# A change to a kernel

A Trainium2 kernel in raw Bass for eight cores. Each change is traced through the code before it is run; then its result is given, and at the end why.

## The inputs

The reference program's inputs, by name, type and shape, before any split over the cores:

~~~text
L0_attn_x: float32 [4, 4096, 1024]
L0_attn_A_ssm: float32 [1024, 16]
L0_attn_B_ssm: float32 [1024, 16]
L0_attn_C_ssm: float32 [1024, 16]
L0_attn_D_ssm: float32 [1024]
L0_attn_scale1: float32 [1024]
L0_attn_scale2: float32 [1024]
L0_attn_w1: float32 [1024, 4096]
L0_attn_b1: float32 [4096]
L0_attn_w2: float32 [4096, 1024]
L0_attn_b2: float32 [1024]
L0_ffn_g_shared: float32 [1024]
L0_ffn_W1_s: float32 [2, 1024, 4096]
L0_ffn_b1_s: float32 [2, 4096]
L0_ffn_W2_s: float32 [2, 4096, 1024]
L0_ffn_b2_s: float32 [2, 1024]
L0_ffn_g_routed: float32 [1024]
L0_ffn_W1_r: float32 [8, 1024, 4096]
L0_ffn_b1_r: float32 [8, 4096]
L0_ffn_W2_r: float32 [8, 4096, 1024]
L0_ffn_b2_r: float32 [8, 1024]
L0_ffn_centroids: float32 [1024, 8]
~~~

## The kernel

This version passes the check below. Parts that the changes do not touch are left out, as marked.

~~~python
import contextlib
import numpy as np
import ml_dtypes
import concourse.bass as bass
import concourse.mybir as mybir
from concourse.bass_utils import run_bass_kernel_spmd
F32 = mybir.dt.float32
BF16 = mybir.dt.bfloat16
AF = mybir.ActivationFunctionType
ALU = mybir.AluOpType
AX = mybir.AxisListType
D = 1024
G = 8
NS = 16
HID = 4096
NH = HID // 128
NER, NES = 8, 2
EPS_LN = 1e-5
EPS_RMS = 1e-6
EPS_FFN = 1.1920929e-7
TT = 512
# ... lines 22 to 24 left out
NI = len(SLOTS)
T0 = [sum(SLOTS[:i]) for i in range(NI + 1)]
NPT = T0[NI]
BT = 512
NSLOT = 8
# ... lines 30 to 32 left out
CB = 64
NG4 = 32
def build_program(NT=4):
    TC = NT * TT
    NC = TC // CL
    NTG = TC // 128
    nc = bass.Bass("TRN2", target_bir_lowering=False)
    dr = {}
    def din(name, shape, dt=F32):
        dr[name] = nc.dram_tensor(name, list(shape), dt, kind="ExternalInput")
# ... lines 43 to 81 left out
    xs_d = nc.dram_tensor("xs_d", [NPT * 128, D], BF16, kind="Internal")
# ... lines 83 to 88 left out
    with es:
        def sbt(name, shape, dt=F32):
            return es.enter_context(nc.sbuf_tensor(name, list(shape), dt))
        def sem(name):
            return es.enter_context(nc.semaphore(name))
        XB = sbt("XB", (128, 2 * G * TC))
        BIG = XB[:, 0:G * TC]
        XR = XB[:, G * TC:2 * G * TC]
        MXS = sbt("MXS", (128, 8192))
        SCR = sbt("SCR", (128, 9536))
        COEF = sbt("COEF", (128, 320))
        IDXH = sbt("IDXH", (128, NI * 8))
        BIA = sbt("BIA", (128, (1 + NES) * NH))
        B1T = sbt("B1T", (128, 2 * NH))
        B2ROW = sbt("B2ROW", (128, D))
        CENT = sbt("CENT", (128, G * NER))
        IOT = sbt("IOT", (128, 96))
        IDE = sbt("IDE", (128, 128))
        IDB = sbt("IDB", (128, 128), BF16)
# ... lines 108 to 110 left out
        ps = [es.enter_context(nc.psum_tensor(f"ps{i}", [128, TT], F32))
# ... lines 112 to 115 left out
        st_z = [sem(f"st_z{i}") for i in range(4)]
        ld_zx = sem("ld_zx")
        ld_b2a = sem("ld_b2a")
        ld_ring = [sem(f"ld_ring{i}") for i in range(NSLOT)]
        ld_b2s = sem("ld_b2s")
        zero_xs = sem("zero_xs")
# ... lines 122 to 129 left out
        dve_done = sem("dve_done")
        AT = {}
# ... lines 132 to 135 left out
        act_norm = sem("act_norm")
# ... lines 137 to 140 left out
        act_x = sem("act_x")
        act_st4 = sem("act_st4")
        act_acc = sem("act_acc")
        act_sig = sem("act_sig")
        act_u = sem("act_u")
# ... lines 146 to 149 left out
        pe_v = sem("pe_v")
        pe_y = sem("pe_y")
        pe_zs = sem("pe_zs")
# ... lines 153 to 159 stand in the diff
        pe_u2 = sem("pe_u2")
        pe_tr = sem("pe_tr")
        pe_r1 = sem("pe_r1")
# ... lines 163 to 188 left out
        ABc = B2ROW[:, 256:512]
        RR = B2ROW[:, 512:640]
        INV = B2ROW[:, 640:768]
        MS = B2ROW[:, 768:896]
# ... lines 193 to 199 stand in the diff
                "p (c g) -> p c g", g=32)
        def Te(g):
            o = (g % 16) * 128
            return SCR[:, o:o + 128]
# ... lines 204 to 224 left out
        xn_bf = MXS[:, :].bitcast(BF16)
        xn_v = xn_bf.rearrange("p (dg t) -> p dg t", t=TC)
        def cv8(i):
            return COEF[:, 280 + i * G:280 + (i + 1) * G]
        MVB = 8192 + 1208
        R8 = [SCR[:, 8192 + 128 * i:8192 + 128 * (i + 1)] for i in range(7)]
        LG, SG, M1, M2, EX, TQ, CU = R8
        MB = SCR[:, 9088:9152].bitcast(BF16)
        MV = SCR[:, 9152:9184]
        ST6 = SCR[:, 9184:9208]
# ... lines 235 to 239 left out
        CS8 = SCR[:, 9464:9472]
# ... lines 241 to 256 left out
        def over_e(col, e=8):
            return col.unsqueeze(2).broadcast_to(
                [col.shape[0], col.shape[1], e])
# ... lines 260 to 270 left out
        uh_all = XR[:, 0:8192].bitcast(BF16)
        uh_all = XR[:, 0:8192].bitcast(BF16)
        hR = XR[:, 0:8192].bitcast(BF16)
        hF = XR[:, 0:4096].bitcast(BF16)
# ... lines 275 to 281 stand in the diff
        ygat = [[XR[:, (2 * a + b) * 1024:(2 * a + b + 1) * 1024]
                 for b in range(2)] for a in range(4)]
        MEAN = MV.rearrange("p (g c) -> p g c", c=2)[:, :, 0]
        VAR = MV.rearrange("p (g c) -> p g c", c=2)[:, :, 1]
        def uh(tg):
            return uh_all[:, tg * 1024:(tg + 1) * 1024]
        def acc(tg, dmh=None):
            if dmh is None:
                return BIG[:, tg * 1024:(tg + 1) * 1024]
            return BIG[:, tg * 1024 + dmh * 512:tg * 1024 + (dmh + 1) * 512]
        def ystage(s_):
            return XR[:, 8192 + s_ * 512:8192 + (s_ + 1) * 512]
        def ring(j):
            o = (j % NSLOT) * 1024
            return SCR[:, o:o + 1024].bitcast(BF16)
        def chunk(u, kind):
            return u * 4 + kind + (0 if u < NUA else NI * 32)
# ... lines 299 to 304 stand in the diff
        NCONST = 11
        DC_N = 40
        @block.vector
        def _(vector):
            n = [0]
            def done(ins, *key):
                ins.then_inc(dve_done, 1)
                n[0] += 1
                if key:
                    AT[key] = n[0]
            def own():
                vector.wait_ge(dve_done, n[0])
            def tt_(out, a, c, op, *key):
                own()
                done(vector.tensor_tensor(out, a, c, op), *key)
            def ts_(out, a, s1, s2, op0, op1, *key):
                own()
                done(vector.tensor_scalar(out, a, s1, s2, op0, op1), *key)
            def stt_(out, a, s, c, op0, op1, *key):
                own()
                done(vector.scalar_tensor_tensor(out, a, s, c, op0, op1),
                     *key)
# ... lines 327 to 357 left out
            for sb in range(4):
                c0 = sb * CB
                mu, va, ve, rs, qv, nt = [
                    t[:, c0:c0 + CB] for t in (MU, VAR_, VE_, RS_, QV_, NT2)]
                aa, ab = AAc[:, c0:c0 + CB], ABc[:, c0:c0 + CB]
                b0 = 2 * (sb % 2)
# ... lines 364 to 385 left out
                if sb >= 2:
                    own()
                    done(vector.reciprocal(
                        RR[:, (sb - 2) * CB:(sb - 1) * CB], qv))
                own()
                for c in range(c0, c0 + DC_N):
# ... lines 392 to 397 stand in the diff
                o = 4096 + (k % 2) * 512
                done(vector.tensor_tensor(
                    SCR[:, o:o + 512].rearrange("p (g q n) -> p g q n",
                                                q=G, n=NS),
# ... lines 402 to 438 left out
            for blk in range(17):
# ... lines 440 to 445 left out
                if blk > 0:
                    tb = blk - 1
                    vector.wait_ge(pe_mt, tb + 1)
                    done(vector.tensor_tensor(
                        xn_v[:, :, tb * 128:(tb + 1) * 128].rearrange(
                            "p q (c i) -> p q c i", i=CL),
                        ps_bf(4 + tb % 4).rearrange(
# ... lines 453 to 532 stand in the diff
            tt_(LG, LG, TQ, ALU.subtract)
            tt_(g3(LG), g3(LG), over_e(RS), ALU.mult, "lg")
# ... lines 535 to 574 left out
            done(vector.tensor_copy(
                BS8, CU.rearrange("p (e g) -> p e g", e=8)[:, :, NTG - 1]))
# ... lines 577 to 585 stand in the diff
            done(vector.reduce_sum(
                NB8, TQ.rearrange("p (e k) -> p e k", e=8), AX.X))
            for i in sorted(range(NI), key=lambda i: -SLOTS[i]):
# ... lines 589 to 595 left out
                tt_(TQ[:, 0:8], TQ[:, 0:8], TIE, ALU.add)
                own()
                done(vector.max(TQ[:, 8:16], TQ[:, 0:8]))
# ... lines 599 to 604 stand in the diff
            done(vector.memset(RST, 1.0))
            own()
# ... lines 607 to 619 left out
            stt_(IDX.rearrange("p (b c) -> p b c", c=NCH), over_e(EID, NCH),
                 float(NCH * 128), over_g(CI, NI), ALU.mult, ALU.add)
            stt_(IDH.rearrange("p (b c) -> p b c", c=8), over_e(EID, 8),
                 float(8 * 128), over_g(CI[:, 0:8], NI), ALU.mult, ALU.add)
# ... lines 624 to 629 stand in the diff
                own()
                done(vector.reduce_sum(PF, g3(TQ), AX.X))
                tt_(gs_(PA), over_e(PF, NI), over_g(LO15, NTG), ALU.subtract)
# ... lines 633 to 636 left out
                tt_(gs_(PA), gs_(PA), over_g(BASE, NTG), ALU.add)
                tt_(PA, PA, PB, ALU.mult)
                own()
# ... lines 640 to 652 stand in the diff
                    vector.wait_ge(pe_tr, T0[i] + tt + 1)
                    bank = (4 if i == 0 else 4 - 4 * ((i - 1) % 2)) + tt
# ... lines 655 to 660 left out
            for i in range(NI):
# ... lines 662 to 665 left out
                for dmh in range(2):
                    vector.wait_ge(pe_r2, i * 16 + dmh * 8 + 8)
# ... lines 668 to 690 left out
        def _(scalar):
            scalar.wait_ge(dve_done, AT[("const",)])
            scalar.wait_ge(ld_ssm, NSSM * 16)
            scalar.activation(Vc, Ac, AF.Exp).then_inc(act_set, 1)
            scalar.activation(Wc, Ac, AF.Exp, scale=-1.0
                              ).then_inc(act_set, 1)
            scalar.activation(T1, At, AF.Exp).then_inc(act_set, 1)
# ... lines 698 to 700 left out
            scalar.activation(Tc, Ac, AF.Exp).then_inc(act_set, 1)
            scalar.wait_ge(dve_done, AT[("lat",)])
            scalar.wait_ge(act_set, 4)
            scalar.activation(At, T1, AF.Exp).then_inc(act_set, 1)
            scalar.activation(dA16, T1, AF.Exp, scale=float(CL)
                              ).then_inc(act_set, 1)
            scalar.activation(Vc, Ac, AF.Exp, scale=J15).then_inc(act_set, 1)
            scalar.wait_ge(dve_done, AT[("ema",)])
            for i in range(CL):
                scalar.activation(Wc[:, i * 128:(i + 1) * 128], T1, AF.Exp,
                                  scale=float(i + 1)).then_inc(act_set, 1)
# ... lines 712 to 716 left out
            for sb in range(4):
# ... lines 718 to 726 left out
                ve, rs, qv = [t[:, c0:c0 + CB] for t in (VE_, RS_, QV_)]
                scalar.wait_ge(dve_done, AT[("ve0", sb)])
                scalar.activation(rs, ve, AF.Ln).then_inc(act_st, 1)
# ... lines 730 to 739 left out
                for c in range(c0 + DC_N, c0 + CB):
                    scalar.activation(
                        XBc[:, c, :], XBc[:, c, :], AF.Identity,
                        bias=ABc[:, c:c + 1], scale=AAc[:, c:c + 1]
                        ).then_inc(act_norm, 1)
# ... lines 745 to 779 left out
            scalar.activation(INV, MS, AF.Ln, scale=1.0 / D, bias=EPS_RMS
                              ).then_inc(act_inv, 1)
            scalar.wait_ge(act_inv, 1)
# ... lines 783 to 841 stand in the diff
                base = 4 * (i % 2)
                scalar.wait_ge(ld_b1[i % 2], 16 * (i // 2 + 1))
                for hsub in range(NH):
                    scalar.wait_ge(pe_r1, i * NH + hsub + 1)
                    scalar.activation(
                        hR[:, hsub * BT:hsub * BT + 128 * SLOTS[i]],
                        ps[base + hsub % 4][:, 0:128 * SLOTS[i]], AF.Gelu,
                        bias=B1T[:, (i % 2) * NH + hsub:
                                 (i % 2) * NH + hsub + 1]
                        ).then_inc(act_r, 1)
            for s_ in range(4):
                scalar.wait_ge(st_y[s_], 16 * ((2 * NPT + 3 - s_) // 4))
# ... lines 854 to 856 left out
        def _(tensor):
            tensor.wait_ge(ld_ssm, NSSM * 16)
            tensor.wait_ge(dve_done, AT[("kv",)])
            for i in range(CL):
                ins = tensor.matmul(
                    ps[4 + i // 4][:, (i % 4) * 128:(i % 4 + 1) * 128],
                    SHIFT[:, i * 128:(i + 1) * 128], KV, start=True, stop=True)
                if i % 4 == 3:
                    ins.then_inc(pe_tc, 1)
            for sb in range(4):
                c0 = sb * CB
                b0 = 2 * (sb % 2)
# ... lines 869 to 871 left out
                for m in range(16):
                    ins = tensor.matmul(
# ... lines 874 to 876 left out
                ins.then_inc(pe_sum, 1)
                for s_ in range(4):
                    tensor.wait_ge(act_sq, 4 * sb + s_ + 1)
                    for m in range(4):
                        ins = tensor.matmul(
# ... lines 882 to 885 left out
                    ins.then_inc(pe_sq, 1)
            def to_states(k):
                tensor.wait_ge(dve_done, AT[("ve", k)])
                if k >= 2:
                    tensor.wait_ge(dve_done, AT[("scan", k - 2)])
                for gi in range(4):
                    g = 4 * k + gi
                    ins = tensor.matmul(
# ... lines 894 to 896 left out
                ins.then_inc(pe_v, 1)
# ... lines 898 to 901 left out
            tensor.wait_ge(dve_done, AT[("norm", 3)])
            tensor.wait_ge(act_norm, 4 * (CB - DC_N))
            tensor.wait_ge(act_tc, 4)
            to_states(0)
            for k in range(NG4):
# ... lines 907 to 912 left out
                for gi in range(4):
# ... lines 914 to 917 left out
                    ins = tensor.matmul(y, We(g), Sb(g)[:, 127:255],
                                        start=False, stop=True)
                ins.then_inc(pe_y, 1)
                if k >= 2:
                    sum_squares(k - 2)
            sum_squares(NG4 - 2)
# ... lines 924 to 930 stand in the diff
                    tensor.wait_ge(dve_done, AT[("mT", blk - 4)])
                for c in range(8):
                    ins = tensor.transpose(
                        ps_bf(4 + blk % 4)[:, c * 128:(c + 1) * 128],
# ... lines 935 to 1041 stand in the diff
                for tt in range(SLOTS[i]):
                    for dg in range(G):
                        ins = tensor.transpose(
# ... lines 1045 to 1047 left out
                    ins.then_inc(pe_tr, 1)
            tensor.wait_ge(dve_done, AT[("u2", NUA * 32 - 1)])
            tensor.wait_ge(act_u, NUA * 16)
            transposes(0, 4)
            for i in range(NI):
# ... lines 1053 to 1058 left out
                for hc in range(NCH):
                    j = j0 + hc
                    tensor.wait_ge(ld_ring[j % NSLOT], 16 * (j // NSLOT + 1))
                    w1c = ring(j)
                    for hs in range(2):
                        hsub = hc * 2 + hs
                        if hsub >= 4:
                            tensor.wait_ge(act_r, i * NH + hsub - 3)
                        last = None
                        for dg in range(G):
                            last = tensor.matmul(
# ... lines 1070 to 1075 left out
                        last.then_inc(pe_r1, 1)
# ... lines 1077 to 1084 left out
                for dmh in range(2):
                    bank = other if dmh == 0 else base
                    if dmh == 1:
                        tensor.wait_ge(act_r, (i + 1) * NH)
                    for h4 in range(8):
                        j = j0 + NCH + dmh * 8 + h4
                        tensor.wait_ge(ld_ring[j % NSLOT],
                                       16 * (j // NSLOT + 1))
                        w2c = ring(j)
                        last = None
                        for hq in range(4):
                            hsub = h4 * 4 + hq
                            if dmh == 0:
                                tensor.wait_ge(act_r, i * NH + hsub + 1)
                            for tt in range(SLOTS[i]):
                                last = tensor.matmul(
# ... lines 1101 to 1105 left out
                        last.then_inc(pe_r2, 1)
            tensor.wait_ge(dve_done, AT[("y", NI - 1, 1)])
            tensor.wait_ge(act_r, NI * NH)
# ... lines 1109 to 1111 left out
        def _(gpsimd):
# ... lines 1113 to 1137 left out
            def freed(j):
                jr = j - NUA * 4
                if jr < 0 or jr >= NI * 32:
# ... lines 1141 to 1147 stand in the diff
                    i, kind = jr // 32, jr % 32
                    if kind < NCH:
                        gpsimd.wait_ge(pe_r1, i * NH + (kind + 1) * 2)
                    else:
                        gpsimd.wait_ge(pe_r2, i * 16 + kind - NCH + 1)
            def put_rows():
                gpsimd.wait_ge(dve_done, AT[("idx",)])
                gpsimd.wait_ge(zero_xs, 16 * NPT)
# ... lines 1156 to 1163 left out
            def load_unit(u):
                e, c = u // 8, u % 8
                for kind in range(4):
# ... lines 1167 to 1175 left out
                    gpsimd.dma_start(out=ring(j),
                                     in_=src[ch * 128:(ch + 1) * 128, :]
                                     ).then_inc(ld_ring[j % NSLOT], 16)
                    if u >= 2:
# ... lines 1180 to 1186 stand in the diff
            for i in range(NI):
                j0 = NUA * 4 + i * 32
                if i >= 2:
                    gpsimd.wait_ge(act_r, (i - 1) * NH)
# ... lines 1191 to 1196 left out
                for hc in range(NCH):
                    j = j0 + hc
                    freed(j - NSLOT)
                    gpsimd.indirect_dma_start(
# ... lines 1201 to 1207 left out
                        ).then_inc(ld_ring[j % NSLOT], 16)
                if i == 0:
                    gpsimd.wait_ge(dve_done, AT[("acc0", NTG - 1)])
# ... lines 1211 to 1217 left out
                for kk in range(NCH):
                    j = j0 + NCH + kk
                    freed(j - NSLOT)
                    gpsimd.indirect_dma_start(
# ... lines 1222 to 1224 left out
                        ).then_inc(ld_ring[j % NSLOT], 16)
            for u in range(NUA, NU):
                load_unit(u)
            for s_ in range(4):
                gpsimd.wait_ge(st_y[s_], 16 * ((2 * NPT + 3 - s_) // 4))
# ... lines 1230 to 1240 left out
        def _(sync):
            def put_y(i):
                for dmh in range(2):
                    for tt in range(SLOTS[i]):
                        k = 2 * T0[i] + dmh * SLOTS[i] + tt
                        r0 = (T0[i] + tt) * 128
                        sync.wait_ge(dve_done, AT[("y", i, dmh)]
# ... lines 1248 to 1266 left out
            for sb in range(4):
                src = dr["xp" if sb < 2 else "x"]
                lo = (sb % 2) * CB
                for q in range(G):
                    sync.dma_start(
                        out=chunks(sb // 2, q, lo, lo + CB),
                        in_=rows(src, q, lo, lo + CB)).then_inc(ld_x[sb], 16)
            for dst, src in [
# ... lines 1275 to 1280 left out
                    (cv8(1), dr["s2_r"][:, :]),
                    (cv8(3), dr["gs_r"][:, :]),
                    (cv8(4), dr["gr_r"][:, :]),
# ... lines 1284 to 1289 stand in the diff
                    sync.dma_start(
# ... lines 1291 to 1304 stand in the diff
                            "p (t d) -> p t d", d=D),
# ... lines 1306 to 1320 stand in the diff
                           ).then_inc(ld_b2s, 16)
            sync.wait_ge(put_xs, 2 * NTG * 16)
# ... lines 1323 to 1335 left out
            for tg in range(NTG):
                sync.wait_ge(dve_done, AT[("u2", NU * 32 - 16 + tg)])
                sync.dma_start(
                    out=out_h[tg * 128:(tg + 1) * 128, :],
                    in_=acc(tg)).then_inc(st_out, 16)
            sync.wait_ge(st_out, 16 * NTG)
# ... lines 1342 to 1420 left out
    TC = 2048
    NT = TC // TT
    x = np.asarray(inputs["L0_attn_x"], np.float32)
    shared = _prep_shared(inputs)
    zeros = np.zeros((TC, D), np.float32)
# ... lines 1426 to 1436 left out
~~~

## The check

Each version is built for the chip and then run in the instruction-level simulator with its race detector on. The run must end, and the outputs must be finite and agree with the reference within bounds. A version can fail by a data race, a semaphore race, a deadlock, NaN or inf, wrong values, a read of memory that it has not written, or a refusal by the build. The simulator fills memory that was never written with NaN and refuses most reads of bytes that still belong to an earlier tile.

## Change 1, to the kernel above

~~~diff
--- before.py
+++ after.py
@@ -153,7 +153,6 @@
         pe_mt = sem("pe_mt")
         pe_xt = sem("pe_xt")
         pe_lg = sem("pe_lg")
-        pe_cs = sem("pe_cs")
         pe_ut = sem("pe_ut")
         pe_rk = sem("pe_rk")
         pe_u1 = sem("pe_u1")
@@ -193,7 +192,8 @@
         XBc = XB[:, :].rearrange("p (c g) -> p c g", g=128)
         XRc = XR.rearrange("p (c g) -> p c g", g=128)
         mbf = BIG[:, 0:8192].bitcast(BF16)
-        ZER = SCR[:, 8192:9216]
+        B2A = SCR[:, 8192:9216]
+        ZER = B2ROW[:, 0:512]
         def sqx(i):
             o = 6144 + (i % 2) * 1024
             return MXS[:, o:o + 1024].bitcast(BF16).rearrange(
@@ -275,7 +275,7 @@
         hS = XR[:, 8192:12288].bitcast(BF16)
         xs_sb = XR[:, 12288:14336].bitcast(BF16)
         B2T = XR[:, 12288:13312]
-        XT = [XR[:, 8192:9216], XR[:, 9216:10240]]
+        XT = [XR[:, 13312:14336], XR[:, 14336:15360]]
         ZX = XR[:, 4096:12288]
         xgT = [XR[:, 14336:16384].bitcast(BF16),
                XR[:, 10240:12288].bitcast(BF16)]
@@ -299,6 +299,11 @@
         def ps_bf(i):
             return ps[i][:, :].bitcast(BF16)
         NF = 8
+        def order2(u):
+            parts = ([range(4), range(4, NTG)] if u == NF - 1
+                     else [range(NTG)])
+            return [(dmh, tg) for ts in parts for dmh in range(2)
+                    for tg in ts]
         NU = NF + NES * 8
         NUA = NU - 2
         NSSM = 13
@@ -392,6 +397,9 @@
                     done(vector.tensor_scalar(
                         XBc[:, c, :], XBc[:, c, :], AAc[:, c:c + 1],
                         ABc[:, c:c + 1], ALU.mult, ALU.add), "norm", sb)
+            vector.wait_ge(act_norm, 4 * (CB - DC_N))
+            own()
+            done(vector.memset(ZER, 0.0), "zeros")
             def expand_v(k):
                 if k >= 2:
                     vector.wait_ge(pe_v, k - 1)
@@ -453,80 +461,108 @@
                             "p (c q i) -> p q c i", q=G, i=CL),
                         cv8(1).unsqueeze(2).unsqueeze(3).broadcast_to(
                             [128, G, 8, CL]), ALU.mult), "mT", tb)
-            done(vector.memset(ZER, 0.0), "zeros")
             def unit(u):
-                if 2 <= u < 6:
-                    vector.wait_ge(ld_zx, 32 * (u - 1))
+                if 4 <= u < 8:
+                    vector.wait_ge(ld_zx, 32 * (u - 3))
                     own()
                     for zx in range(2):
                         for t in range(4):
-                            tg = (u - 2) * 4 + t
+                            tg = (u - 4) * 4 + t
                             o = zx * 4096 + t * 1024
                             done(vector.tensor_tensor(
                                 acc(tg), acc(tg), ZX[:, o:o + 1024],
                                 ALU.add), "zx", u)
                         own()
-                for dmh in range(2):
-                    for tg in range(NTG):
-                        k = u * 32 + dmh * 16 + tg
-                        vector.wait_ge(pe_u2, k + 1)
-                        if u == 0:
-                            done(vector.tensor_tensor(
-                                acc(tg, dmh), ps[4 + k % 4][:, :],
-                                B2ROW[:, dmh * 512:(dmh + 1) * 512],
-                                ALU.add), "u2", k)
-                            continue
-                        vector.wait_ge(dve_done, n[0] - 8)
+                for s_, (dmh, tg) in enumerate(order2(u)):
+                    k = u * 32 + s_
+                    vector.wait_ge(pe_u2, k + 1)
+                    if u == 0:
                         done(vector.tensor_tensor(
-                            acc(tg, dmh), acc(tg, dmh), ps[4 + k % 4][:, :],
+                            acc(tg, dmh), ps[4 + k % 4][:, :],
+                            B2A[:, dmh * 512:(dmh + 1) * 512],
                             ALU.add), "u2", k)
-            vector.wait_ge(ld_b2a, 16)
-            for u in range(NF):
-                unit(u)
-            vector.wait_ge(zero_xs, 16 * NPT)
-            own()
-            done(vector.memset(EX, 1.0), "ones32")
-            own()
-            for tg in range(NTG):
+                        continue
+                    vector.wait_ge(dve_done, n[0] - 8)
+                    done(vector.tensor_tensor(
+                        acc(tg, dmh), acc(tg, dmh), ps[4 + k % 4][:, :],
+                        ALU.add), "u2", k)
+                    if u == NF - 1 and s_ in (11, 14, 17, 20):
+                        stats(s_ // 3 - 3)
+                    if u == NF - 1 and s_ == 22:
+                        scales_a(0)
+                    if u == NF - 1 and s_ == 28:
+                        scales_b(0)
+            def stats(tg):
                 own()
                 for hh in range(2):
-                    done(vector.bn_stats(ST6[:, hh * 6:hh * 6 + 6],
-                                         acc(tg, hh)), "bn", tg)
-                own()
-                done(vector.bn_aggr(MV[:, tg * 2:tg * 2 + 2],
-                                    ST6[:, 0:12]))
-                vector.wait_ge(pe_lg, tg + 1)
-                done(vector.tensor_copy(LG[:, tg * 8:tg * 8 + 8],
-                                        ps[4 + tg % 2][:, 0:8]), "lgraw", tg)
-            vector.wait_ge(pe_cs, 1)
-            done(vector.tensor_copy(CS8, ps[6][:, 0:8]), "cs")
-            ts_(VE, VAR, EPS_LN, None, ALU.add, ALU.bypass, "ve")
-            own()
-            done(vector.reciprocal(QV, VE))
-            tt_(QV, QV, VAR, ALU.mult, "qv")
-            vector.wait_ge(act_st4, 4)
-            tt_(NT_, RS, RS, ALU.mult)
-            tt_(NT_, NT_, VE, ALU.mult)
-            ts_(NT_, NT_, -0.5, 1.5, ALU.mult, ALU.add)
-            tt_(RS, RS, NT_, ALU.mult)
-            tt_(AA, RS, I4, ALU.mult)
-            stt_(AB, MEAN, -1.0, AA, ALU.mult, ALU.mult)
-            ts_(S1, RS, 1.0, None, ALU.add, ALU.bypass)
-            stt_(SB, MEAN, -1.0, RS, ALU.mult, ALU.mult, "coef4")
-            own()
-            for tg in range(NTG + 1):
-                if tg < NTG:
+                    done(vector.bn_stats(
+                        ST6[:, hh * 6:hh * 6 + 6], acc(tg, hh)))
+                own()
+                done(vector.bn_aggr(MV[:, tg * 2:tg * 2 + 2], ST6[:, 0:12]))
+            def scales_a(grp):
+                c = slice(4 * grp, 4 * grp + 4)
+                ts_(VE[:, c], VAR[:, c], EPS_LN, None, ALU.add, ALU.bypass,
+                    "ve4", grp)
+                own()
+                done(vector.reciprocal(QV[:, c], VE[:, c]))
+                tt_(QV[:, c], QV[:, c], VAR[:, c], ALU.mult, "qv4", grp)
+            def scales_b(grp):
+                c = slice(4 * grp, 4 * grp + 4)
+                vector.wait_ge(act_st4, 4 * grp + 4)
+                tt_(NT_[:, c], RS[:, c], RS[:, c], ALU.mult)
+                tt_(NT_[:, c], NT_[:, c], VE[:, c], ALU.mult)
+                ts_(NT_[:, c], NT_[:, c], -0.5, 1.5, ALU.mult, ALU.add)
+                tt_(RS[:, c], RS[:, c], NT_[:, c], ALU.mult)
+                tt_(AA[:, c], RS[:, c], I4[:, c], ALU.mult)
+                stt_(AB[:, c], MEAN[:, c], -1.0, AA[:, c], ALU.mult,
+                     ALU.mult)
+                ts_(S1[:, c], RS[:, c], 1.0, None, ALU.add, ALU.bypass)
+                stt_(SB[:, c], MEAN[:, c], -1.0, RS[:, c], ALU.mult,
+                     ALU.mult)
+                own()
+            def normal(grp):
+                for tg in range(4 * grp, 4 * grp + 4):
                     done(vector.tensor_scalar(
                         uh(tg), acc(tg), AA[:, tg:tg + 1], AB[:, tg:tg + 1],
                         ALU.mult, ALU.add), "uh", tg)
-                if tg > 0:
-                    tp = tg - 1
-                    vector.wait_ge(pe_ut, tp + 1)
-                    done(vector.tensor_tensor(
-                        xn_v[:, :, tp * 128:(tp + 1) * 128],
-                        ps_bf(6 + tp % 2).rearrange("p (dg t) -> p dg t",
-                                                    t=128),
-                        over_e(cv8(3), 128), ALU.mult), "xnT", tp)
+            def features(tg):
+                vector.wait_ge(pe_ut, tg + 1)
+                done(vector.tensor_tensor(
+                    xn_v[:, :, tg * 128:(tg + 1) * 128],
+                    ps_bf(6).rearrange("p (dg t) -> p dg t", t=128),
+                    over_e(cv8(3), 128), ALU.mult), "xnT", tg)
+            vector.wait_ge(ld_b2a, 16)
+            for u in range(NF - 1):
+                unit(u)
+            own()
+            done(vector.memset(EX, 1.0), "ones32")
+            own()
+            unit(NF - 1)
+            own()
+            normal(0)
+            for grp in range(4):
+                t0, more = 4 * grp, grp < 3
+                if more:
+                    stats(t0 + 4)
+                    stats(t0 + 5)
+                features(t0)
+                if more:
+                    stats(t0 + 6)
+                    stats(t0 + 7)
+                features(t0 + 1)
+                if more:
+                    scales_a(grp + 1)
+                features(t0 + 2)
+                features(t0 + 3)
+                if more:
+                    scales_b(grp + 1)
+                    normal(grp + 1)
+            vector.wait_ge(pe_lg, NTG)
+            done(vector.tensor_copy(LG, ps[7][:, 0:128]))
+            done(vector.tensor_copy(CS8, ps[7][:, 128:136]), "lgraw")
+            vector.wait_ge(act_acc, NTG)
+            own()
+            unit(NF)
             vector.wait_ge(ld_b2s, 32)
             tt_(B2ROW[:, :], B2ROW[:, :], B2T, ALU.add, "b2sum")
             tt_(g3(TQ), over_e(MEAN), over_g(CS8, NTG), ALU.mult)
@@ -577,9 +613,7 @@
             tt_(CU, CU, EX, ALU.subtract)
             tt_(g3(EX), CU.rearrange("p (e g) -> p g e", e=8),
                 g3(ps[4][:, 0:128]), ALU.add, "rank")
-            vector.wait_ge(act_acc, NTG)
-            own()
-            unit(NF)
+            unit(NF + 1)
             tt_(TQ.rearrange("p (e k) -> p e k", e=8), over_e(BS8, 16),
                 over_g(K128, 8), ALU.is_gt)
             own()
@@ -599,6 +633,7 @@
                 ts_(oh, TQ[:, 0:8], TQ[:, 8:9], None, ALU.is_equal,
                     ALU.bypass)
                 stt_(NB8, oh, -float(size), NB8, ALU.mult, ALU.add)
+            own()
             es_ = lambda ap: ap.rearrange("p (e s) -> p e s", e=8)
             ohe = OH.rearrange("p (s e) -> p e s", e=8)
             own()
@@ -624,6 +659,7 @@
             ts_(BIX, EID, 128.0, CI[:, 0:1], ALU.mult, ALU.add)
             own()
             done(vector.tensor_copy(EIX, EID))
+            unit(NF + 2)
             gs_ = lambda ap: ap.rearrange("p (g s) -> p g s", s=NI)
             for mm_, pf_, pu in ((M1, P1F, P1U), (M2, P2F, P2U)):
                 tt_(TQ, EX, mm_, ALU.mult)
@@ -640,13 +676,13 @@
                 done(vector.reduce_sum(PF, gs_(PA), AX.X))
                 own()
                 done(vector.tensor_copy(pu, PF), "idx")
-            unit(NF + 1)
+            unit(NF + 3)
             own()
             for tg in range(NTG):
                 done(vector.tensor_tensor(acc(tg), acc(tg), B2ROW[:, :],
                                           ALU.add), "acc0", tg)
             own()
-            for u in range(NF + 2, NUA):
+            for u in range(NF + 4, NUA):
                 unit(u)
             def xg_evac(i):
                 for tt in range(SLOTS[i]):
@@ -783,59 +819,79 @@
             scalar.activation(INV, INV, AF.Exp, scale=-0.5
                               ).then_inc(act_inv, 1)
             scalar.wait_ge(act_inv, 2)
-            for blk in range(16):
+            def scale_y(blk):
                 for c in range(8 * blk + 2, 8 * blk + 8):
                     scalar.activation(
                         mbf[:, c * 128:(c + 1) * 128], XRc[:, c, :],
                         AF.Copy, scale=INV[:, c:c + 1]).then_inc(act_mb, 1)
+            def gelu(u, hsub, tq, l):
+                hid = hF if u < NF else hS
+                col = u * 4 + hsub
+                scalar.wait_ge(pe_u1, u * 16 + l + 1)
+                scalar.activation(
+                    hid[:, hsub * TC + tq * TT:hsub * TC + (tq + 1) * TT],
+                    ps[l % 4][:, :], AF.Gelu,
+                    bias=BIA[:, col:col + 1]).then_inc(act_u, 1)
+            def quarter(u, tq):
+                for hsub in range(4):
+                    gelu(u, hsub, tq, tq * 4 + hsub)
             def unit(u):
-                hid = hF if u < NF else hS
-                e, c = u // 8, u % 8
                 for hsub in range(4):
                     for tq in range(NT):
-                        l = hsub * NT + tq
-                        scalar.wait_ge(pe_u1, u * 16 + l + 1)
-                        if u == 0 and hsub == 0 and tq == 0:
-                            scalar.wait_ge(st_z[0], 128)
-                        col = e * NH + c * 4 + hsub
-                        scalar.activation(
-                            hid[:, hsub * TC + tq * TT:
-                                hsub * TC + (tq + 1) * TT],
-                            ps[l % 4][:, :], AF.Gelu,
-                            bias=BIA[:, col:col + 1]).then_inc(act_u, 1)
+                        gelu(u, hsub, tq, hsub * NT + tq)
             scalar.wait_ge(ld_const, NCONST * 16)
-            for u in range(NF):
+            for blk in range(8):
+                scale_y(blk)
+            scalar.wait_ge(st_z[0], 128)
+            quarter(0, 0)
+            for tq in (1, 2):
+                for blk in range(4 * tq + 4, 4 * tq + 8):
+                    scale_y(blk)
+                quarter(0, tq)
+            quarter(0, 3)
+            for u in range(1, NF):
                 unit(u)
-            for tg in range(NTG):
-                b0 = (tg % 2) * 2
-                scalar.wait_ge(pe_xt, tg + 1)
+            def scales(grp):
+                c = slice(4 * grp, 4 * grp + 4)
+                scalar.wait_ge(dve_done, AT[("ve4", grp)])
+                scalar.activation(RS[:, c], VE[:, c], AF.Ln
+                                  ).then_inc(act_st4, 1)
+                scalar.wait_ge(act_st4, 4 * grp + 1)
+                scalar.activation(RS[:, c], RS[:, c], AF.Exp, scale=-0.5
+                                  ).then_inc(act_st4, 1)
+                scalar.wait_ge(dve_done, AT[("qv4", grp)])
+                scalar.activation(I4[:, c], QV[:, c], AF.Ln, bias=EPS_FFN
+                                  ).then_inc(act_st4, 1)
+                scalar.wait_ge(act_st4, 4 * grp + 3)
+                scalar.activation(I4[:, c], I4[:, c], AF.Exp, scale=-0.5
+                                  ).then_inc(act_st4, 1)
+            def raw_features(tg):
                 if tg >= 2:
                     scalar.wait_ge(pe_lg, tg - 1)
                 for hh in range(2):
+                    scalar.wait_ge(pe_xt, 2 * tg + hh + 1)
                     scalar.activation(XT[tg % 2][:, hh * 512:hh * 512 + 512],
-                                      ps[b0 + hh][:, :],
+                                      ps[4 + hh][:, :],
                                       AF.Copy).then_inc(act_x, 1)
-            scalar.wait_ge(dve_done, AT[("ve",)])
-            scalar.activation(RS, VE, AF.Ln).then_inc(act_st4, 1)
-            scalar.wait_ge(act_st4, 1)
-            scalar.activation(RS, RS, AF.Exp, scale=-0.5
-                              ).then_inc(act_st4, 1)
-            scalar.wait_ge(dve_done, AT[("qv",)])
-            scalar.activation(I4, QV, AF.Ln, bias=EPS_FFN
-                              ).then_inc(act_st4, 1)
-            scalar.wait_ge(act_st4, 3)
-            scalar.activation(I4, I4, AF.Exp, scale=-0.5
-                              ).then_inc(act_st4, 1)
-            for tg in range(NTG):
-                scalar.wait_ge(dve_done, AT[("uh", tg)])
-                scalar.activation(acc(tg), acc(tg), AF.Identity,
-                                  bias=SB[:, tg:tg + 1],
-                                  scale=S1[:, tg:tg + 1]
-                                  ).then_inc(act_acc, 1)
+            scales(0)
+            for grp in range(4):
+                for t in range(4):
+                    raw_features(4 * grp + t)
+                    if t == 2 and grp < 3:
+                        scales(grp + 1)
+                for tg in range(4 * grp, 4 * grp + 4):
+                    scalar.wait_ge(dve_done, AT[("uh", tg)])
+                    scalar.activation(acc(tg), acc(tg), AF.Identity,
+                                      bias=SB[:, tg:tg + 1],
+                                      scale=S1[:, tg:tg + 1]
+                                      ).then_inc(act_acc, 1)
+                if grp > 0:
+                    quarter(NF, grp - 1)
+            quarter(NF, 3)
             scalar.wait_ge(dve_done, AT[("lg",)])
             scalar.activation(SG, LG, AF.Exp, scale=-1.0
                               ).then_inc(act_sig, 1)
-            for u in range(NF, NUA):
+            for u in range(NF + 1, NUA):
                 unit(u)
             scalar.wait_ge(put_xs, 2 * NTG * 16)
             for i in range(NI):
@@ -924,7 +980,7 @@
             sum_squares(NG4 - 1)
             tensor.wait_ge(ld_const, NCONST * 16)
             tensor.wait_ge(dve_done, AT[("ms",)])
-            for blk in range(16):
+            def y_features(blk):
                 tensor.wait_ge(dve_done, AT[("mb", blk)])
                 tensor.wait_ge(act_mb, 6 * (blk + 1))
                 if blk >= 4:
@@ -935,107 +991,117 @@
                         mbf[:, (8 * blk + c) * 128:(8 * blk + c + 1) * 128],
                         IDB[:, :])
                 ins.then_inc(pe_mt, 1)
+            def hidden(u, hsub, tq, l):
+                j, hs = chunk(u, hsub // 2), hsub % 2
+                tensor.wait_ge(ld_ring[j % NSLOT], 16 * (j // NSLOT + 1))
+                w1c = ring(j)
+                if u * 16 + l >= 4:
+                    tensor.wait_ge(act_u, u * 16 + l - 3)
+                last = None
+                for dg in range(G):
+                    last = tensor.matmul(
+                        ps[l % 4][:, :],
+                        w1c[:, dg * 256 + hs * 128:
+                            dg * 256 + (hs + 1) * 128],
+                        xn_bf[:, dg * TC + tq * TT:dg * TC + (tq + 1) * TT],
+                        start=(dg == 0), stop=(dg == G - 1))
+                last.then_inc(pe_u1, 1)
+            def quarter(u, tq):
+                for hsub in range(4):
+                    hidden(u, hsub, tq, tq * 4 + hsub)
+            def sums2(u):
+                hid = hF if u < NF else hS
+                for s_, (dmh, tg) in enumerate(order2(u)):
+                    k = u * 32 + s_
+                    j = chunk(u, 2 + dmh)
+                    w2c = ring(j)
+                    if tg % 4 == 0:
+                        tensor.wait_ge(ld_ring[j % NSLOT],
+                                       16 * (j // NSLOT + 1))
+                        tq = tg // 4
+                        tensor.wait_ge(act_u, u * 16 + (
+                            4 * tq + 4 if u in (0, NF) else 13 + tq))
+                    if k >= 4:
+                        tensor.wait_ge(dve_done, AT[("u2", k - 4)])
+                    last = None
+                    for hsub in range(4):
+                        last = tensor.matmul(
+                            ps[4 + k % 4][:, :],
+                            hid[:, hsub * TC + tg * 128:
+                                hsub * TC + (tg + 1) * 128],
+                            w2c[:, hsub * 512:(hsub + 1) * 512],
+                            start=(hsub == 0), stop=(hsub == 3))
+                    last.then_inc(pe_u2, 1)
             def unit(u):
-                hid = hF if u < NF else hS
-                for kind in range(2):
-                    j = chunk(u, kind)
-                    tensor.wait_ge(ld_ring[j % NSLOT], 16 * (j // NSLOT + 1))
-                    w1c = ring(j)
-                    for hs in range(2):
-                        for tq in range(NT):
-                            l = (kind * 2 + hs) * NT + tq
-                            k = u * 16 + l
-                            if k >= 4:
-                                tensor.wait_ge(act_u, k - 3)
-                            if kind == 0 and hs == 0 and u == 0:
-                                tensor.wait_ge(dve_done,
-                                               AT[("mT", tq * 4 + 3)])
-                            if kind == 0 and hs == 0 and u == NF:
-                                tensor.wait_ge(dve_done,
-                                               AT[("xnT", tq * 4 + 3)])
-                            last = None
-                            for dg in range(G):
-                                last = tensor.matmul(
-                                    ps[l % 4][:, :],
-                                    w1c[:, dg * 256 + hs * 128:
-                                        dg * 256 + (hs + 1) * 128],
-                                    xn_bf[:, dg * TC + tq * TT:
-                                          dg * TC + (tq + 1) * TT],
-                                    start=(dg == 0), stop=(dg == G - 1))
-                            last.then_inc(pe_u1, 1)
-                if u == NF:
+                for hsub in range(4):
+                    for tq in range(NT):
+                        hidden(u, hsub, tq, hsub * NT + tq)
+                if u == NF + 1:
                     tensor.wait_ge(dve_done, AT[("mb",)])
                     tensor.matmul(ps[4][:, 0:128], TRI[:, :], MB,
                                   start=True, stop=True)
                     tensor.matmul(ps[5][:, 0:128], ONE[:, :], MB,
                                   start=True, stop=True).then_inc(pe_rk, 1)
                     tensor.wait_ge(dve_done, AT[("rank",)])
-                for dmh in range(2):
-                    j = chunk(u, 2 + dmh)
-                    tensor.wait_ge(ld_ring[j % NSLOT], 16 * (j // NSLOT + 1))
-                    w2c = ring(j)
-                    for tg in range(NTG):
-                        k = u * 32 + dmh * 16 + tg
-                        if dmh == 0 and tg % 4 == 0:
-                            tensor.wait_ge(act_u, u * 16 + 12 + tg // 4 + 1)
-                        if k >= 4:
-                            tensor.wait_ge(dve_done, AT[("u2", k - 4)])
-                        last = None
-                        for hsub in range(4):
-                            last = tensor.matmul(
-                                ps[4 + k % 4][:, :],
-                                hid[:, hsub * TC + tg * 128:
-                                    hsub * TC + (tg + 1) * 128],
-                                w2c[:, hsub * 512:(hsub + 1) * 512],
-                                start=(hsub == 0), stop=(hsub == 3))
-                        last.then_inc(pe_u2, 1)
-            for u in range(NF):
+                sums2(u)
+            for blk in range(8):
+                y_features(blk)
+            for tq in range(NT):
+                tensor.wait_ge(dve_done, AT[("mT", tq * 4 + 3)])
+                quarter(0, tq)
+                if tq < 2:
+                    for blk in range(4 * tq + 8, 4 * tq + 12):
+                        y_features(blk)
+            sums2(0)
+            for u in range(1, NF):
                 unit(u)
             tensor.wait_ge(dve_done, AT[("ones32",)])
-            tensor.wait_ge(act_u, NF * 16)
-            last = None
+            tensor.wait_ge(dve_done, AT[("u2", NF * 32 - 1)])
             for dg in range(G):
-                last = tensor.matmul(ps[6][:, 0:8], EX,
-                                     CENT[:, dg * 8:(dg + 1) * 8],
-                                     start=(dg == 0), stop=(dg == G - 1))
-            last.then_inc(pe_cs, 1)
+                tensor.matmul(ps[7][:, 128:136], EX,
+                              CENT[:, dg * 8:(dg + 1) * 8],
+                              start=(dg == 0), stop=(dg == G - 1))
             def logits(tg):
                 tensor.wait_ge(act_x, 2 * tg + 2)
-                if tg >= 2:
-                    tensor.wait_ge(dve_done, AT[("lgraw", tg - 2)])
                 last = None
                 for dg in range(G):
                     last = tensor.matmul(
-                        ps[4 + tg % 2][:, 0:8],
+                        ps[7][:, tg * 8:tg * 8 + 8],
                         XT[tg % 2][:, dg * 128:(dg + 1) * 128],
                         CENT[:, dg * 8:(dg + 1) * 8],
                         start=(dg == 0), stop=(dg == G - 1))
                 last.then_inc(pe_lg, 1)
             for tg in range(NTG):
-                b0 = (tg % 2) * 2
-                if tg >= 2:
-                    tensor.wait_ge(act_x, 2 * (tg - 1))
+                for hh in range(2):
+                    if tg >= 1:
+                        tensor.wait_ge(act_x, 2 * (tg - 1) + hh + 1)
+                    for dg in range(4 * hh, 4 * hh + 4):
+                        ins = tensor.transpose(
+                            ps[4 + hh][:, (dg % 4) * 128:
+                                       (dg % 4 + 1) * 128],
+                            acc(tg)[:, dg * 128:(dg + 1) * 128], IDE[:, :])
+                    ins.then_inc(pe_xt, 1)
+                tensor.wait_ge(dve_done, AT[("uh", tg)])
+                if tg >= 1:
+                    tensor.wait_ge(dve_done, AT[("xnT", tg - 1)])
                 for dg in range(G):
                     ins = tensor.transpose(
-                        ps[b0 + dg // 4][:, (dg % 4) * 128:
-                                         (dg % 4 + 1) * 128],
-                        acc(tg)[:, dg * 128:(dg + 1) * 128], IDE[:, :])
-                ins.then_inc(pe_xt, 1)
+                        ps_bf(6)[:, dg * 128:(dg + 1) * 128],
+                        uh(tg)[:, dg * 128:(dg + 1) * 128], IDB[:, :])
+                ins.then_inc(pe_ut, 1)
                 if tg > 0:
                     logits(tg - 1)
-            logits(NTG - 1)
-            for tg in range(NTG):
-                tensor.wait_ge(dve_done, AT[("uh", tg)])
-                if tg >= 2:
-                    tensor.wait_ge(dve_done, AT[("xnT", tg - 2)])
-                else:
-                    tensor.wait_ge(dve_done, AT[("cs",)])
-                for dg in range(G):
-                    ins = tensor.transpose(
-                        ps_bf(6 + tg % 2)[:, dg * 128:(dg + 1) * 128],
-                        uh(tg)[:, dg * 128:(dg + 1) * 128], IDB[:, :])
-                ins.then_inc(pe_ut, 1)
-            for u in range(NF, NUA):
+                if tg == NTG - 1:
+                    logits(tg)
+                if tg % 4 == 3 and tg > 3:
+                    tq = tg // 4 - 1
+                    tensor.wait_ge(dve_done, AT[("xnT", tq * 4 + 3)])
+                    quarter(NF, tq)
+            tensor.wait_ge(dve_done, AT[("xnT", NTG - 1)])
+            quarter(NF, 3)
+            tensor.wait_ge(dve_done, AT[("lgraw",)])
+            sums2(NF)
+            for u in range(NF + 1, NUA):
                 unit(u)
             def transposes(i, bank):
                 tensor.wait_ge(ld_xs, 16 * (i + 1))
@@ -1141,7 +1207,11 @@
                     u = (j if jr < 0 else j - NI * 32) // 4
                     kind = j % 4
                     if kind < 2:
-                        gpsimd.wait_ge(pe_u1, u * 16 + (kind + 1) * 8)
+                        gpsimd.wait_ge(pe_u1, u * 16 + (
+                            14 + 2 * kind if u in (0, NF)
+                            else (kind + 1) * 8))
+                    elif u == NF - 1:
+                        gpsimd.wait_ge(pe_u2, u * 32 + 20 + 12 * (kind - 2))
                     else:
                         gpsimd.wait_ge(pe_u2, u * 32 + (kind - 1) * 16)
                 else:
@@ -1180,7 +1250,7 @@
                         copies(2)
             for u in range(NUA):
                 load_unit(u)
-                if u == NF + 2:
+                if u == NF + 4:
                     put_rows()
             for k in range(3):
                 gpsimd.wait_ge(copy_w[k], 16 * ((192 + 2 - k) // 3))
@@ -1284,6 +1354,13 @@
                     (BIA[:, 0:NH], dr["b1a_r"][:, :]),
                     (BIA[:, NH:(1 + NES) * NH], dr["b1s_r"][:, :])]:
                 sync.dma_start(out=dst, in_=src).then_inc(ld_const, 16)
+            sync.wait_ge(dve_done, AT[("norm", 3)])
+            sync.dma_start(out=B2A, in_=dr["b2a0"][:, :]
+                           ).then_inc(ld_b2a, 16)
+            sync.wait_ge(dve_done, AT[("zeros",)])
+            for i in range(NPT):
+                sync.dma_start(out=xs_d[i * 128:(i + 1) * 128, :],
+                               in_=ZER.bitcast(BF16)).then_inc(zero_xs, 16)
             sync.wait_ge(dve_done, AT[("z", NG4 - 1)])
             for b in range(4):
                 for q in range(G):
@@ -1291,14 +1368,12 @@
                         out=rows(z_d, q, 32 * b, 32 * b + 32),
                         in_=chunks(1, q, 32 * b, 32 * b + 32)
                         ).then_inc(st_z[b], 16)
-            sync.wait_ge(dve_done, AT[("mT", 15)])
-            sync.dma_start(out=B2ROW[:, :], in_=dr["b2a0"][:, :]
-                           ).then_inc(ld_b2a, 16)
             for b in range(4):
                 sync.wait_ge(st_z[b], 128)
+            sync.wait_ge(dve_done, AT[("mT", 15)])
             for b in range(4):
                 if b > 0:
-                    sync.wait_ge(dve_done, AT[("zx", b + 1)])
+                    sync.wait_ge(dve_done, AT[("zx", b + 3)])
                 for t, src in ((0, z_d), (1, dr["x"])):
                     sync.dma_start(
                         out=ZX[:, t * 4096:(t + 1) * 4096].rearrange(
@@ -1306,15 +1381,8 @@
                         in_=src[b * 512:(b + 1) * 512, :].rearrange(
                             "(t p) d -> p t d", p=128)
                         ).then_inc(ld_zx, 16)
-                if b == 0:
-                    sync.wait_ge(dve_done, AT[("zeros",)])
-                    for i in range(NPT):
-                        sync.dma_start(
-                            out=xs_d[i * 128:(i + 1) * 128, :],
-                            in_=ZER[:, 0:512].bitcast(BF16)
-                            ).then_inc(zero_xs, 16)
-            sync.wait_ge(dve_done, AT[("u2", 31)])
-            sync.wait_ge(dve_done, AT[("zx", 5)])
+            sync.wait_ge(zero_xs, 16 * NPT)
+            sync.wait_ge(dve_done, AT[("zx", 7)])
             sync.dma_start(out=B2ROW[:, :], in_=dr["b2s0"][:, :]
                            ).then_inc(ld_b2s, 16)
             sync.dma_start(out=B2T, in_=dr["b2s1"][:, :]
~~~

### Trace

1. Hunks in order.
 - `pe_cs` goes.
 - `B2A` takes SCR 8192:9216 and `ZER` becomes B2ROW 0:512.
 - `XT` moves to XR 13312:15360.
 - `order2` reorders the second-layer sums of unit 7.
 - DVE: `zeros` moves to just after the normalisation, and `zx` moves to units 4..7. Statistics, scales, `normal` and `features` run per group of four. Logits are copied once from ps[7]. Units 8..11 move among the routing code.
 - ACT: units 0 and 8 run in quarters among `scale_y`, `raw_features` and `scales`.
 - PE: `y_features`, `hidden`, `quarter` and `sums2`, with single banks 6 and 7.
 - gpsimd: `freed` counts, and `put_rows` after unit 12.
 - sync: early B2A and `zero_xs` loads, and a `zx` wait of b+3.

2. ZER. `ABc = B2ROW[:, 256:512]` is read as bias by ACT's normalisation, and ZER covers it. Could the memset overtake those reads? DVE first executes `wait_ge(act_norm, 4 * (CB - DC_N))` = 96, all of ACT's normalising instructions, then `own()` for its own. RR, INV and MS start at 512 and are untouched. The zero DMAs read ZER after `zeros`. The next writer, b2s0 into B2ROW, is behind `wait_ge(zero_xs, 16 * NPT)`. INV's readers precede `mT`, hence `zx` 7. ZER's 512 fp32 words make 1024 bf16, one row of D. Ordered.

3. B2A. It overlays R8, MB, MV and ST6 up to 9208. Unit 0 is the only reader, after `ld_b2a` 16. EX is set after unit 6 with `own()`, and the first ST6 write is in unit 7. The load is issued after `norm`,3. Whether some other state-space temporary lies in SCR 8192:9216 is decided by left-out lines; the printed ones there (`Te` up to 2048, the expand buffer 4096:5120) stay clear.

4. Start of unit 0. PE runs y 0..7, quarter 0, y 8..11, quarter 1, y 12..15, quarters 2 and 3. ACT runs scale_y 0..7, quarter 0, scale_y 8..11, quarter 1, scale_y 12..15, quarters 2 and 3. Does either wait on the other in a ring? PE quarter 0 needs `mT` 3 and no new `act_u`. y(8) needs act_mb 54, which ACT reaches after four gelus that need pe_u1 1..4, already issued. Quarter 1 (l=4) needs act_u 1. Nothing closes a cycle.

5. hF is XR 0:4096, chunks 0..31. ACT writes it after pe_u1, which follows `mT` 3, hence `mb` 0..3 and act_mb 24; the z store of these chunks is covered by st_z[0] 128. ZX (4096:12288) loads only after all st_z and `mT` 15. xn columns written for later blocks are disjoint from the columns a quarter reads. The y transposes use banks 4..7, the quarters 0..3.

6. Ring counts. In units 0 and 8, l = 4·tq + hsub. Chunk 0 last serves l=13, count 14; chunk 1 l=15, count 16: `14 + 2 * kind` matches. In unit 7, `order2` gives s_ 0..7 for tg 0..3, 8..19 for dmh 0, 20..31 for dmh 1. The last use of chunk 2 is s_ 19, count 20; of chunk 3, 32. Both match. `sums2` waits act_u 4·tq+4 for quartered units and 13+tq otherwise, which is the last gelu for that tq in each order. The bias column u·4+hsub equals e·32+c·4+hsub.

7. Unit 7 on DVE. `zx` adds tg 12..15 at its start. `stats` at s_ 11, 14, 17, 20 gives indices 0, 1, 2, 3, all complete since s_ 7 and covered by `own()`. scales_b at s_ 28 waits act_st4 4; ACT reaches scales(0) after unit 7's gelus, which PE produced before sums2. ACT's `ve4`,0 is issued at s_ 22. No ring.

8. uh over XR 0:8192 overlaps hF and ZX. `normal(0)` follows the last unit 7 u2, so PE has finished hF, and ZX was consumed at the start of unit 7. hS 8192:12288, B2T 12288:13312 and XT 13312:15360 do not meet, which explains the XT move.

9. Transposes and logits.
 - Banks 4 to 7 are free after `u2` 255, for which PE waits.
 - Bank 4+hh: PE waits act_x 2(tg-1)+hh+1 before rewriting. For tg=1, hh=0 that is 1; for tg=15, hh=1 it is 30.
 - Bank 6: PE waits `xnT` tg-1.
 - XT: ACT waits pe_lg tg-1, the logits of tg-2.
 - Bank 7: the centroid sum and sixteen logits groups occupy disjoint columns. The Trainium skill's PSUM page says `first_mm` clears a bank's written bits but keeps data, and here each group ends before the next starts, so no open sum is lost. DVE reads only after pe_lg 16, and PE's in-order completion covers the centroid sum, so the removed `pe_cs` is replaced.

10. Group pipeline. Could scales(1) hang? ACT waits `ve4`,1 after raw(2). DVE issues scales_a(1) after features(1), needing pe_ut 2; PE's tg=1 needs act_x from raw(0) only. scales_b(1) needs act_st4 8, then normal(1) releases PE's uh(4). At tg=7 PE runs quarter(8,0), l 0..3, needing act_u 125..128, already there. Quarter(8,1) at tg=11 needs 129..132, given by ACT at the end of group 1. In group 3 ACT needs pe_xt 32 and pe_lg 14; PE gives both before logits(15). Quarters 2 and 3 follow on both sides. It progresses.

11. acc. ACT rescales tg after raw_features of the group (pe_xt) and `uh` tg; DVE's stats precede `uh`. unit(8) on DVE follows act_acc 16. For sums2(8), PE waits `lgraw`, `xnT` 15 and act_x 32 (inside logits), so banks 4 to 7 are free.

12. Later units. PE's rank matmuls move to u=9 and wait `mb`, which DVE issues after all of unit 8; `rank` precedes unit 9's sums on both engines. ACT reaches unit 9 after `lg`, which DVE issues after unit 8. Units 10 and 11 sit either side of `idx` on DVE, PE simply runs on. put_rows after loading unit 12 waits `idx`, which needs only unit 10. `acc0` still has an `own()` on both sides.

13. sync. x loads precede the wait on `norm`,3, so `zeros` is reachable. `zx` waits are 4, 5, 6, matching keys set in those units; ld_zx counts 32·(u-3) match. b2s waits zx 7, and DVE's `b2sum` comes later.

14. Forecast: no printed line yields a fault. The riskiest new access is the early overwriting of B2ROW 0:512 by `ZER`, closed by `vector.wait_ge(act_norm, 4 * (CB - DC_N))` with `own()`; the residual doubt is B2A's early load, which rests on left-out placements. A pass is expected.

Verdict before the run: it passes the check (chance of passing: 77 in 100).

### Result

The version passed the check.

## Why change 1 passed

A near version deadlocked:

~~~text
DeadlockException: Deadlock detected!
simulate(): machine quiescent with 5 timeline(s) still parked — deadlock:
  Core 0: PE waits for DVE, DVE waits for PE.
  Core 0: PE is stuck at I-6886 (EventSemaphore, just before kernel.py:949): dve_done (Sem139) is 245 and must be >= 809. DVE I-385 (TensorScalarPtr, kernel.py:432) would add 1, but comes 1 instruction after I-384, where DVE is stuck; 1568 more instructions would add to it.
  Core 0: DVE is stuck at I-384 (EventSemaphore, just before kernel.py:432): pe_v (Sem158) is 0 and must be >= 1. PE I-6890 (Matmult, kernel.py:949) would add 1, but comes 4 instructions after I-6886, where PE is stuck; 31 more instructions would add to it.
[cut]
~~~

From that version to this one:

~~~diff
--- before.py
+++ after.py
@@ -503,8 +503,8 @@
                 c = slice(4 * grp, 4 * grp + 4)
                 ts_(VE[:, c], VAR[:, c], EPS_LN, None, ALU.add, ALU.bypass,
-                    "ve", grp)
+                    "ve4", grp)
                 own()
                 done(vector.reciprocal(QV[:, c], VE[:, c]))
-                tt_(QV[:, c], QV[:, c], VAR[:, c], ALU.mult, "qv", grp)
+                tt_(QV[:, c], QV[:, c], VAR[:, c], ALU.mult, "qv4", grp)
             def scales_b(grp):
                 c = slice(4 * grp, 4 * grp + 4)
@@ -854,5 +854,5 @@
             def scales(grp):
                 c = slice(4 * grp, 4 * grp + 4)
-                scalar.wait_ge(dve_done, AT[("ve", grp)])
+                scalar.wait_ge(dve_done, AT[("ve4", grp)])
                 scalar.activation(RS[:, c], VE[:, c], AF.Ln
                                   ).then_inc(act_st4, 1)
@@ -860,5 +860,5 @@
                 scalar.activation(RS[:, c], RS[:, c], AF.Exp, scale=-0.5
                                   ).then_inc(act_st4, 1)
-                scalar.wait_ge(dve_done, AT[("qv", grp)])
+                scalar.wait_ge(dve_done, AT[("qv4", grp)])
                 scalar.activation(I4[:, c], QV[:, c], AF.Ln, bias=EPS_FFN
                                   ).then_inc(act_st4, 1)
~~~

It could most easily break in the wait table. `done(ins, *key)` stores `AT[key] = n[0]`, so a key used twice keeps the later count. PE's `to_states(k)` waits on `AT[("ve", k)]`, with k an integer. The regrouped statistics also need a key with an integer, the group number 0 to 3. The new code names it `"ve4"`, and ACT's `scales(grp)` waits on `AT[("ve4", grp)]`; no entry is shared.

The near version called it `"ve", grp`. Its `scales_a(0)` overwrote `("ve", 0)` with the count of an instruction in unit 7. PE, apparently at `to_states(0)`, then needed `dve_done` 809 while it stood at 245. DVE could not go on: its wait asks for `pe_v` 1. That wait stands just before a TensorScalarPtr at line 432, among lines left out, so it is not the one in `expand_v`, which a `tensor_tensor` follows. PE would post that increment four instructions later. The message names this PE and DVE ring; the overwrite is read from the code. The old code's key `("ve",)` had no integer and could not collide. Whether `("qv", grp)` collided is not shown: no printed line uses `("qv", k)` elsewhere.

On a chip. No chip run of this version is shown, and a pass in the simulator leaves that open.

The trace in hindsight. The pass rested on steps 4, 7, 9 and 10, which follow the PE, ACT and DVE waits without finding a ring; their counts recompute (act_mb 54, act_x 30, act_u 129 to 132). The trace did not test the new names against the existing keys of `AT`: it uses `ve4` in steps 7 and 10 without asking why the name is not `ve`, so the danger the near version met went unexamined. Step 3 left B2A's early load to left-out lines, and step 14 repeats that doubt; the pass settles it for the simulator.

To carry over. When a change adds keyed entries to a table such as `AT` that keeps only the last count, compare each new key, its integer range included, with every existing key that an engine waits on.
